# A change to a kernel

A Trainium2 kernel in raw Bass. Each change is traced through the code before it is run; then its result is given, and at the end why.

## The inputs

From the reference program:

~~~python
kernel_name = 'mk_decoder_preln_d4_seqx_r8_fec6e7'
~~~

The reference program's inputs, by name, type and shape:

~~~text
x: float32 [8, 256, 128]
ctx_1024: float32 [8, 512, 128]
mask_SxS2_bf1: bool [256, 512]
mask_BxS2_ik0: int32 [8, 512]
L0_attn_w_qkv: float32 [128, 3072]
L0_attn_w_out: float32 [1024, 128]
L0_attn_b_out: float32 [128]
L0_xattn_Wq: float32 [128, 128]
L0_xattn_bq: float32 [128]
L0_xattn_Wk: float32 [128, 128]
L0_xattn_bk: float32 [128]
L0_xattn_Wv: float32 [128, 128]
L0_xattn_bv: float32 [128]
L0_xattn_Wo: float32 [128, 128]
L0_xattn_bo: float32 [128]
L0_ffn_gate_w: float32 [8, 128]
L0_ffn_w13_weight: float32 [8, 512, 128]
L0_ffn_w2_weight: float32 [8, 128, 256]
L1_attn_Wq: float32 [128, 128]
L1_attn_bq: float32 [128]
L1_attn_Wk: float32 [128, 128]
L1_attn_bk: float32 [128]
L1_attn_Wv: float32 [128, 128]
L1_attn_bv: float32 [128]
L1_xattn_Wq: float32 [128, 128]
L1_xattn_bq: float32 [128]
L1_xattn_Wk: float32 [128, 128]
L1_xattn_bk: float32 [128]
L1_xattn_Wv: float32 [128, 128]
L1_xattn_bv: float32 [128]
L1_ffn_W_r: float32 [128, 128]
L1_ffn_W_k: float32 [128, 128]
L1_ffn_W_v: float32 [128, 128]
L1_ffn_mu_r: float32 [128]
L1_ffn_mu_k: float32 [128]
L2_attn_W_qkv: float32 [128, 384]
L2_attn_b_qkv: float32 [384]
L2_attn_W_proj: float32 [128, 128]
L2_attn_b_proj: float32 [128]
L2_xattn_Wq: float32 [128, 128]
L2_xattn_bq: float32 [128]
L2_xattn_Wk: float32 [128, 128]
L2_xattn_bk: float32 [128]
L2_xattn_Wv: float32 [128, 128]
L2_xattn_bv: float32 [128]
L2_xattn_Wo: float32 [128, 128]
L2_xattn_bo: float32 [128]
L2_ffn_clip_x: float32 [1]
L2_ffn_clip_down: float32 [1]
L2_ffn_w_gate: float32 [352, 128]
L2_ffn_w_up: float32 [352, 128]
L2_ffn_w_down: float32 [128, 352]
L3_attn_W_q: float32 [128, 128]
L3_attn_b_q: float32 [128]
L3_attn_W_k: float32 [128, 128]
L3_attn_b_k: float32 [128]
L3_attn_W_v: float32 [128, 128]
L3_attn_b_v: float32 [128]
L3_attn_W_o: float32 [128, 128]
L3_attn_b_o: float32 [128]
L3_xattn_Wq: float32 [128, 128]
L3_xattn_Wk: float32 [128, 128]
L3_xattn_Wv: float32 [128, 128]
L3_xattn_Wo: float32 [128, 128]
L3_xattn_Wg: float32 [128, 128]
L3_xattn_bg: float32 [128]
L3_ffn_qweights: int32 [6, 128, 128]
L3_ffn_scales: float32 [6, 128, 8]
L3_ffn_biases: float32 [6, 128]
L3_ffn_lora_a: float32 [6, 32, 128]
L3_ffn_lora_b: float32 [6, 128, 32]
L3_ffn_ln_gamma: float32 [3, 128]
L3_ffn_ln_beta: float32 [3, 128]
~~~

## The kernel

This version passes the check below. Parts that the changes do not touch are left out, as marked.

~~~python
from contextlib import ExitStack
import numpy as np
import concourse.bass as bass
from concourse import mybir
F32 = mybir.dt.float32
BF16 = mybir.dt.bfloat16
U8 = mybir.dt.uint8
I32 = mybir.dt.int32
ALU = mybir.AluOpType
ACT = mybir.ActivationFunctionType
X = mybir.AxisListType.X
ENG = mybir.EngineType
P = 128
B, S, SC, D = 8, 256, 512, 128
T = B * S
TC = B * SC
NT = 512
H, DH = 16, 8
PAIRS = H // 2
# ... lines 20 to 24 left out
NEG = -1e30
# ... lines 26 to 39 left out
class Signal:
    def __init__(self, ctx, nc, name):
        self.sem = ctx.enter_context(nc.semaphore(name))
        self.base = 0
    def at(self, n):
        return n + self.base
    def advance(self, n):
        self.base += n
class Signals(dict):
    def __init__(self, ctx, nc):
        self.ctx, self.nc = ctx, nc
# ... lines 51 to 53 left out
    def advance(self, **counts):
        for name, n in counts.items():
            self[name].advance(n)
class Core:
    pass
def setup(nc, ctx, io):
    c = Core()
    c.nc, c.io = nc, io
    def sb(name, shape, dt):
        return ctx.enter_context(nc.sbuf_tensor(name, shape, dt))
    c.xT = sb("xT", [P, T], F32)
    c.xn = sb("xn", [P, T], F32)
    c.mean_w = sb("mean_w", [P, P], F32)
    c.ident = sb("ident", [P, P], F32)
    c.ident_b = sb("ident_b", [P, P], BF16)
    c.consts = sb("consts", [P, CONST_W], F32)
    c.mask_b = sb("mask_b", [P, MASK_W], BF16)
    c.q_stack = [sb(f"q_stack{i}", [P, PAIRS, S], BF16) for i in range(2)]
    c.k_stack = [sb(f"k_stack{i}", [P, PAIRS, SC], BF16) for i in range(2)]
    c.v_pad = [sb(f"v_pad{i}", [P, SC // P, H, VW], F32) for i in range(2)]
    c.kmask_b = sb("kmask_b", [PAIRS, B * S], BF16)
    c.arena = sb("arena", [P, ARENA_W], F32)
# ... lines 76 to 79 left out
    c.sig = Signals(ctx, nc)
# ... lines 81 to 92 left out
NS = len(SHIFTS)
SU = 64
PAD = max(SHIFTS)
MASK_W = 2 * SC + 4 * S + 6 * P + 2 * NS * SU + B * SU
ARENA_W = 26 * 1024
class Carver:
    def __init__(self, c, start=0):
        self.c, self.at = c, start
    def f32(self, *shape):
        n = int(np.prod(shape))
        v = self.c.arena[:, self.at:self.at + n]
        self.at += n
        assert self.at <= ARENA_W, self.at
        return fold(v, shape)
    def bf16(self, *shape):
        n = int(np.prod(shape)) // 2
        v = self.c.arena[:, self.at:self.at + n].bitcast(BF16)
        self.at += n
        assert self.at <= ARENA_W, self.at
        return fold(v, shape)
def head_of(i):
    return 2 * (i // 2) + 1 - i % 2
def fold(v, shape):
    if len(shape) == 1:
        return v
    names = "abcdef"[:len(shape)]
    return v.rearrange(f"p ({' '.join(names)}) -> p {' '.join(names)}", **{n: k for n, k in zip(names, shape)})
def pairs(nc, engine, body):
# ... lines 121 to 163 stand in the diff
def norm_variance(c, pe, square, out):
    for j in range(4):
        mm = c_matmul(pe, out[:, j:j + 1], square[:, j * P:(j + 1) * P], c.mean_w[:, 0:1])
    return mm
def norm_spread(c, pe, rstd, out):
    for j in range(4):
        mm = c_matmul(pe, out[:, j * P:(j + 1) * P], rstd[:, j:j + 1].to_broadcast([P, P]), c.ident[:, :])
# ... lines 171 to 182 stand in the diff
        pe.wait_ge(g["ln_square"].sem, g["ln_square"].at(t + 1))
        norm_variance(c, pe, square[:, t, :], ps[:, 6 + t % 2, 0:4]).then_inc(g["ln_var"].sem, 1)
        if t:
            spread(t - 1)
        if follow and t > 1:
            follow(t - 2)
    spread(3)
    if follow:
        follow(2)
        follow(3)
def norm_act(c, act, centred, square, std, follow=None):
    g, ps = c.sig, c.ps
    def deviation(t):
        act.wait_ge(g["ln_var"].sem, g["ln_var"].at(t + 1))
        act.activation(std[:, 4 * t:4 * t + 4], ps[:, 6 + t % 2, 0:4], ACT.Sqrt,
                       bias=c.consts[:, C_EPS:C_EPS + 1]).then_inc(g["ln_std"].sem, 1)
    act.activation(c.small[:, NT:NT + 1], c.consts[:, C_EPS:C_EPS + 1], ACT.Sqrt)
    for t in range(4):
        act.wait_ge(g["ln_centred"].sem, g["ln_centred"].at(t + 1))
        act.activation(square[:, t, :], centred[:, t, :], ACT.Square).then_inc(g["ln_square"].sem, 1)
        if t:
            deviation(t - 1)
    if follow:
        follow(0)
    deviation(3)
    if follow:
        for t in range(1, 4):
            follow(t)
def norm_dve(c, dve, centred, std, rstd, padded=None):
    g, ps = c.sig, c.ps
    def invert(t):
        dve.wait_ge(g["ln_std"].sem, g["ln_std"].at(t + 1))
        dve.reciprocal(rstd[:, 4 * t:4 * t + 4], std[:, 4 * t:4 * t + 4]).then_inc(g["ln_rstd"].sem, 1)
    def scale(t):
        dve.wait_ge(g["ln_spread"].sem, g["ln_spread"].at(t + 1))
        if padded is None:
            mm = dve.tensor_tensor(c.xn[:, t * NT:(t + 1) * NT], centred[:, t, :], ps[:, t, :], ALU.mult)
        else:
            mm = dve.tensor_tensor(padded[:, 2 * t:2 * t + 2, 1:S + 1],
                                   centred[:, t, :].rearrange("p (b s) -> p b s", b=2),
                                   ps[:, t, :].rearrange("p (b s) -> p b s", b=2), ALU.mult)
        mm.then_inc(g["ln_scaled"].sem, 1)
    for t in range(4):
        dve.wait_ge(g["ln_mean"].sem, g["ln_mean"].at(t + 1))
        dve.tensor_tensor(centred[:, t, :], c.xT[:, t * NT:(t + 1) * NT], ps[:, t, :],
# ... lines 228 to 235 left out
def norm_advance(c):
    c.sig.advance(ln_mean=4, ln_centred=4, ln_square=4, ln_var=4, ln_std=4, ln_rstd=4, ln_spread=4, ln_scaled=4)
def norm_buffers(c, cv):
    return cv.f32(4, NT), cv.f32(4, NT), c.small[:, 0:16], c.small[:, 16:32]
def layer_norm(c, padded=None):
    centred, square, std, rstd = norm_buffers(c, Carver(c))
    with c.nc.Block() as block:
        @block.tensor
        def _(pe):
            norm_pe(c, pe, square, rstd)
        @block.scalar
        def _(act):
            norm_act(c, act, centred, square, std)
        @block.vector
# ... lines 250 to 255 stand in the diff
    NB = XI // P
    kexp = [cv.f32(NB, S) for _ in range(2)]
    w = cv.f32(4 * XI + 1)
    wq, wk = w[:, 0:XI], w[:, XI:2 * XI]
    wv, wo = fold(w[:, 2 * XI:3 * XI], (NB, P)), fold(w[:, 3 * XI:4 * XI], (NB, P))
    bo = w[:, 4 * XI:4 * XI + 1]
# ... lines 262 to 275 left out
    SCALE = XDH ** -0.5
    def heads(v):
        return v.rearrange("p (h d) -> p h d", h=XH)
    def steps(engine, body):
        body(0, 0, True, False)
        body(0, 1, True, True)
        with nc.Fori(1, B // 2, 1, engines=[engine]) as it:
# ... lines 283 to 297 stand in the diff
                    pool.wait_ge(g["q_recip"].sem, g["q_recip"].at(s * 2 + t + 1))
                    pool.tensor_tensor(heads(qtok[par][:, t, :]), heads(qtok[par][:, t, :]),
                                       qrec[t].unsqueeze(2).to_broadcast([P, XH, XDH]), ALU.mult).then_inc(g["q_soft"].sem, 1)
            steps(ENG.Pool, step)
        @block.tensor
        def _(pe):
            pe.wait_ge(g["weights_in"].sem, g["weights_in"].at(16))
            def step(it, par, front, back):
# ... lines 306 to 323 left out
                if back:
                    for u in range(4):
# ... lines 326 to 333 left out
                        for j in range(4):
                            mm = pe.transpose(ps[:, 4 + u % 2, j * P:(j + 1) * P],
                                              kexp[prv][:, 4 * q4 + j, t * P:(t + 1) * P], c.ident[:, :])
# ... lines 337 to 406 left out
        def _(dve):
            def step(it, par, front, back):
# ... lines 409 to 425 left out
                def q_sum(t):
                    dve.wait_ge(g["q_exp"].sem, g["q_exp"].at(s * 2 + t + 1))
                    dve.tensor_reduce(qsum[t], heads(qtok[par][:, t, :]), X, ALU.add).then_inc(g["q_sum"].sem, 1)
# ... lines 429 to 443 left out
                if back:
                    dve.wait_ge(g["k_recip"].sem, g["k_recip"].at(s))
                    for u in range(2):
                        dve.wait_ge(g["context"].sem, g["context"].at(b * 2 + u + 1))
                        cb = ps[:, 4 + u, :].rearrange("p (j d) -> p j d", j=4)
                        for r in (slice(0, 64), slice(64, 128)):
# ... lines 450 to 455 left out
                    q_max(0)
                    q_max(1)
                    q_sum(0)
                    q_sum(1)
                if back:
                    dve.wait_ge(g["out_proj"].sem, g["out_proj"].at(s))
                    xb = c.xT[:, bass.ds(b * S, S)]
# ... lines 463 to 470 stand in the diff
                 ("q_soft", 2), ("k_recip", 1)):
        g[n].advance(k * B)
W_Q, W_K, W_V = 0, P, 2 * P
W_BV, W_BQ, W_BK, W_BO = 3 * P, 4 * P, 4 * P + 1, 4 * P + 2
W_O = 4 * P + 4
W_G = W_O + P
W_BG = W_G + P
A_CTX = 8 * NT
A_SUMMED = 0
A_V = A_SUMMED + GROUPS * T
A_REST = A_V + (TC // P) * P
M_X, M_XT = 0, 2 * SC
M_CAUSAL = M_XT + 4 * S
M_SHIFT = M_CAUSAL + 6 * P
# ... lines 485 to 491 stand in the diff
    eng.dma_start(c.att_w[slot][:, 0:src.shape[1]], src).then_inc(c.sig[f"loaded{slot}"].sem, 16)
STORES = 16 * len(PRODUCTS)
def split_parts(c, nk):
    cv = Carver(c, ARENA_W - 3 * (T + B * nk) // 2)
    return cv.bf16(3, T), cv.bf16(3, B * nk)
def store_parts(c, eng, which, nk, t0, t1, sem):
    qpart, kpart = split_parts(c, nk)
    part, scratch, step = (qpart, c.q_scratch, 2 * S) if which == "q" else (kpart, c.k_scratch, 2 * nk)
    at = slice(t0 * step, t1 * step)
    for r, a, count in PRODUCTS:
# ... lines 502 to 505 left out
        eng.dma_start(scratch[:, r:r + count, at], src).then_inc(sem, 16)
def project(c, slot, nk, from_ctx, key_mask):
    nc, g, ps = c.nc, c.sig, c.ps
    w = c.att_w[slot]
    kv_src = c.arena[:, A_CTX:A_CTX + B * nk] if from_ctx else c.xn[:, :]
    rest = fold(c.arena[:, 0:4 * NT], (4, NT))
    qpart, kpart = split_parts(c, nk)
    vt = fold(c.arena[:, A_V:A_REST], (TC // P, P))
# ... lines 514 to 520 left out
    with nc.Block() as block:
        @block.sync
        def _(sp):
            sp.wait_ge(g["parts"].sem, g["parts"].at(PER))
            store_parts(c, sp, "q", nk, 0, 1, g["stored_first"].sem)
            store_parts(c, sp, "k", nk, 0, 1, g["stored_first"].sem)
            sp.wait_ge(g["stored_first"].sem, g["stored_first"].at(2 * STORES))
            for hf in range(2):
                load_stacks(c, sp, 0, hf, 0, 0, nk, 0 if key_mask else None)
        @block.tensor
        def _(pe):
            pe.wait_ge(g[f"loaded{slot}"].sem, g[f"loaded{slot}"].at(16))
# ... lines 533 to 554 left out
        def _(act):
            act.wait_ge(g[f"loaded{slot}"].sem, g[f"loaded{slot}"].at(16))
# ... lines 557 to 569 left out
        def _(dve):
            dve.wait_ge(g[f"loaded{slot}"].sem, g[f"loaded{slot}"].at(16))
            bv = w[:, W_BV:W_BV + P].unsqueeze(1)
            nv = 0
            for n, (x, part, at, u) in enumerate(units):
# ... lines 575 to 578 left out
                dve.scalar_tensor_tensor(rest[:, n % 4, :], ps[:, n % 4, :], w[:, bias:bias + 1],
                                         part[:, at[0], u * NT:(u + 1) * NT], ALU.add, ALU.subtract).then_inc(g["rest"].sem, 1)
# ... lines 581 to 594 left out
        def _(pool):
            for n, (x, part, at, u) in enumerate(units):
                s = slice(u * NT, (u + 1) * NT)
                pool.wait_ge(g["part1"].sem, g["part1"].at(n + 1))
                pool.tensor_tensor(part[:, at[2], s], rest[:, n % 4, :], part[:, at[1], s], ALU.subtract).then_inc(g["parts"].sem, 1)
    n, nv = len(units), NTI * NKU
    g.advance(qk_proj=n, v_proj=nv, part0=n, rest=n, part1=n, parts=n, v_kept=nv, stored_first=2 * STORES)
# ... lines 602 to 604 left out
def load_stacks(c, sp, par, hf, q_at, k_at, nk, key_mask_at=None):
    sem = c.sig[f"stacked{par}{hf}"].sem
    prs = slice(HALF * hf, HALF * hf + HALF)
    for e in range(2):
        for stack, scratch, at, m in ((c.q_stack, c.q_scratch, q_at, S), (c.k_stack, c.k_scratch, k_at, nk)):
            sp.dma_start(stack[par][64 * e:64 * e + ROW_MASK, prs, 0:m],
                         scratch[:, :, bass.ds(at, m)].rearrange("(q e d) r t -> e (d r) q t", e=2, d=DH)[e, :, prs, :]).then_inc(sem, 16)
        if key_mask_at is not None:
            sp.dma_start(c.k_stack[par][64 * e + ROW_MASK:64 * e + ROW_MASK + 1, prs, 0:nk],
                         c.kmask_b[prs, bass.ds(key_mask_at, S)]).then_inc(sem, 16)
class AttendBuffers:
    def __init__(self, c, wide):
# ... lines 617 to 619 left out
        cv = Carver(c, A_REST)
# ... lines 621 to 679 left out
def attend_pool(c, buf, pool, nch, causal=False):
    g = c.sig
    pool.memset(buf.ones, 1.0).then_inc(g["cleared"].sem, 1)
    pool.wait_ge(g["cleared"].sem, g["cleared"].at(1))
# ... lines 684 to 731 left out
def sum_waits(c, pe, grp, b, first, front, ready="probs"):
# ... lines 733 to 741 left out
def attend_wide(c, masked):
# ... lines 743 to 749 left out
    with nc.Block() as block:
        @block.sync
        def _(sp):
            attend_transfers(c, buf, sp, SC, False)
        @block.gpsimd
        def _(pool):
            attend_pool(c, buf, pool, nch)
# ... lines 757 to 864 left out
        def _(dve):
            def step(s):
                par = s % 2
                for n in range(NSCORE):
# ... lines 869 to 872 left out
                    if masked:
                        dve.tensor_tensor_reduce(buf.junk[t], ps[:, t, :], c.mask_b[:, M_X + t * SC:M_X + (t + 1) * SC], 1.0, FLOOR,
                                                 op0=ALU.add, op1=ALU.max, accum_out=out).then_inc(g["maxed"].sem, 1)
# ... lines 876 to 887 left out
    c.sig.advance(row_max=2 * B, cleared=1, scores=nscore * B, stored_q=STORES, stored_k1=STORES, stored_k2=STORES, stored_k3=STORES, maxed=nscore * B, negmax=2 * B, turned=2 * B, turned_out=2 * B,
                  logits=H * B, probs=H * B, summed=GROUPS * B, summed_out0=2 * B, summed_out1=2 * B, v_padded=B, max_rounded=2 * B,
                  max_placed0=32 * B, max_placed1=32 * B,
                  **{f"stacked{i}{j}": 16 * loads * B // 2 for i in range(2) for j in range(2)})
# ... lines 892 to 901 left out
        def _(sp):
            attend_transfers(c, buf, sp, S, key_mask)
        @block.gpsimd
        def _(pool):
            attend_pool(c, buf, pool, nch, True)
# ... lines 907 to 1049 left out
def shift_attention(c, slot, name):
# ... lines 1051 to 1053 left out
    cv = Carver(c)
# ... lines 1055 to 1062 left out
    centred, square, std, rstd = norm_buffers(c, Carver(c, norm_at))
# ... lines 1064 to 1079 left out
        at = PAD + SU * u - 2 * o
# ... lines 1081 to 1087 left out
    with nc.Block() as block:
        @block.sync
        def _(sp):
            load_weights(c, sp, slot, name)
        @block.gpsimd
        def _(pool):
            pool.memset(kp[:, :, 0:PAD], 0.0).then_inc(g["cleared"].sem, 1)
            pool.memset(vp[:, :, 0:PAD], 0.0).then_inc(g["cleared"].sem, 1)
            pool.memset(pick, 0.0).then_inc(g["cleared"].sem, 1)
            pool.wait_ge(g["cleared"].sem, g["cleared"].at(3))
            for j in range(B // 2):
                r = slice(32 * j, 32 * j + 32)
                pool.tensor_copy(pick[r, 2 * j:2 * j + 2, :],
                                 fold(c.consts[r, C_HEAD:C_HEAD + 2 * P], (2, P))).then_inc(g["picks"].sem, 1)
# ... lines 1102 to 1110 left out
            for u in range(NU):
                if u + 2 < NU:
                    multiply(u + 2)
                for p in added_pairs(u):
                    pv = pairs_out[u % 2][:, p, :, :, :]
                    pool.wait_ge(g["weighted"].sem, g["weighted"].at(weighted[u] + npairs(u) + p + 1))
                    pool.tensor_tensor(pv[:, 0, :, :], pv[:, 0, :, :], pv[:, 1, :, :], ALU.add).then_inc(g["added"].sem, 1)
        @block.tensor
        def _(pe):
            def project(t):
                if t == 0:
                    pe.wait_ge(g[f"loaded{slot}"].sem, g[f"loaded{slot}"].at(16))
# ... lines 1123 to 1201 left out
        def _(act):
            def keep(t):
                if t == 0:
                    act.wait_ge(g[f"loaded{slot}"].sem, g[f"loaded{slot}"].at(16))
# ... lines 1206 to 1218 left out
        def _(dve):
# ... lines 1220 to 1238 left out
            def divide(u):
# ... lines 1240 to 1243 left out
                dve.tensor_reduce(tot, e.rearrange("p o m -> p m o"), X, ALU.add).then_inc(g["summed"].sem, 1)
# ... lines 1245 to 1262 left out
            def residual(u):
                dve.wait_ge(g["out_proj"].sem, g["out_proj"].at(u + 1))
                x = fold(c.xT[:, :], (B, S))[:, :, SU * u:SU * (u + 1)]
                dve.scalar_tensor_tensor(x, ps[:, OB, :].rearrange("p (b n) -> p b n", b=B), w[:, BIAS + 3:BIAS + 4], x,
                                         ALU.add, ALU.add).then_inc(g["residual"].sem, 1)
            dve.wait_ge(g["cleared"].sem, g["cleared"].at(3))
# ... lines 1269 to 1288 left out
    g.advance(cleared=3, picks=4, qkv_kept=12, qkv_proj=12, scores=NU, pool_products=pool_products[-1],
              dve_products=dve_products[-1], weighted=weighted[NU], added=added[NU], less_max=NU, normed=NU, own_weighted=NU,
              own_spread=NU, spread=2 * NU, residual=NU, out_proj=NU, probs=NU, max_raw=NU, summed=NU, recip=NU)
    g[f"loaded{slot}"].advance(16)
def combine(c, slot, guard=False, gated=False):
# ... lines 1294 to 1296 left out
    cv = Carver(c, A_REST)
# ... lines 1298 to 1302 left out
    with nc.Block() as block:
# ... lines 1304 to 1345 left out
        def _(act):
            for t in TS:
                act.wait_ge(g["num"].sem, g["num"].at(t + 1))
                act.activation(num[:, t, :], ps[:, 1 + t % 2, :], ACT.Identity).then_inc(g["num_kept"].sem, 1)
            if gated:
                for t in TS:
                    act.wait_ge(g["gate_in"].sem, g["gate_in"].at(t + 1))
                    act.activation(gate[:, t, :], ps[:, 1 + t % 2, :], ACT.Sigmoid, bias=w[:, W_BG:W_BG + 1])\
                       .then_inc(g["gate_out"].sem, 1)
        @block.vector
        def _(dve):
            def add(t):
# ... lines 1358 to 1376 left out
        def _(pool):
            if gated:
                for t in TS:
                    pool.wait_ge(g["quotient"].sem, g["quotient"].at(t + 1))
                    pool.wait_ge(g["gate_out"].sem, g["gate_out"].at(t + 1))
                    pool.tensor_tensor(out[:, t, :], out[:, t, :], gate[:, t, :], ALU.mult).then_inc(g["divided"].sem, 1)
    g.advance(den=1, den_recip=1, num=NTI, num_kept=NTI, den_spread=NTI, quotient=NTI, out_proj=NTI, residual=NTI)
    if gated:
        g.advance(gate_in=NTI, gate_out=NTI, divided=NTI)
    if guard:
        g.advance(den_fixed=1)
TURN_COLS = 5 + 2 * B
class TurnedWeights:
    def __init__(self, c):
        cv = Carver(c, ARENA_W - 2 * B * P)
        self.turned = cv.f32(2, B, P)
        cv = Carver(c, ARENA_W - 2 * B * P - 4 * B * P - 5 * P)
        self.table = cv.f32(2, B, P)
        self.other = cv.f32(2, B, P)
        self.raw = cv.f32(5, P)
        self.cols = c.small[:, 704:704 + TURN_COLS]
        self.bias = [c.small[:, 736 + B * i:736 + B * i + B] for i in range(4)]
def fetch_turned(c, sp):
    g, tw = c.sig, TurnedWeights(c)
    sp.dma_start(tw.raw.rearrange("p a n -> p (a n)"), c.io["w_l1a"]).then_inc(g["turn_in"].sem, 16)
    sp.dma_start(tw.table.rearrange("p a i n -> p (a i n)"), c.io["rope"]).then_inc(g["turn_in"].sem, 16)
# ... lines 1403 to 1418 left out
def batch_attention(c):
    nc, g, ps = c.nc, c.sig, c.ps
    tw = TurnedWeights(c)
    cv = Carver(c)
# ... lines 1423 to 1430 left out
    centred, square, std, rstd = norm_buffers(c, Carver(c, norm_at))
# ... lines 1432 to 1438 left out
        at = slice(SU * u, SU * (u + 1))
# ... lines 1440 to 1442 left out
    with nc.Block() as block:
        @block.gpsimd
        def _(pool):
            pool.memset(kp[:, 0, :], 0.0).then_inc(g["cleared"].sem, 1)
            pool.memset(vp[:, 0, :], 0.0).then_inc(g["cleared"].sem, 1)
            pool.wait_ge(g["cleared"].sem, g["cleared"].at(2))
# ... lines 1449 to 1456 left out
            for u in range(NU):
                if u + 2 < NU:
                    multiply(u + 2)
                for p in range(ADDED):
                    pv = pairs_out[u % 2][p]
                    pool.wait_ge(g["weighted"].sem, g["weighted"].at((2 * u + 1) * NP + p + 1))
                    pool.tensor_tensor(pv[:, 0, :, :], pv[:, 0, :, :], pv[:, 1, :, :], ALU.add).then_inc(g["added"].sem, 1)
# ... lines 1464 to 1559 left out
        def _(dve):
# ... lines 1561 to 1574 left out
            def divide(u):
                e = soft[u % 2]
                dve.wait_ge(g["probs"].sem, g["probs"].at(u + 1))
                dve.tensor_reduce(total, e.rearrange("p o m -> p m o"), X, ALU.add).then_inc(g["summed"].sem, 1)
                dve.wait_ge(g["summed"].sem, g["summed"].at(2 * u + 1))
                dve.tensor_scalar(total, total, 1.0, None, ALU.add).then_inc(g["summed"].sem, 1)
# ... lines 1581 to 1598 left out
            dve.wait_ge(g["cleared"].sem, g["cleared"].at(2))
# ... lines 1600 to 1618 left out
    g.advance(turn_in=48, turn_made=12, cleared=2, qkv_kept=20, qkv_proj=12, scores=NU,
              pool_products=NU * (NP - 1), dve_products=NU, weighted=2 * NU * NP, added=ADDED * NU, less_max=NU, normed=NU,
              spread=2 * NU, residual=NU, out_proj=NU, probs=NU, max_raw=NU, summed=2 * NU, recip=NU)
def wide_head_attention(c, slot):
    nc, g, ps = c.nc, c.sig, c.ps
    w = c.att_w[slot]
    cv = Carver(c)
# ... lines 1626 to 1643 left out
    with nc.Block() as block:
        @block.sync
        def _(sp):
            def body(it):
                for par in range(2):
                    b = it * 2 + par
                    at = b * SC if isinstance(it, int) else sp.snap(b * SC)
                    if not isinstance(it, int):
                        wait_counted(c, sp, g["v_proj"].sem, g["v_proj"].at(b - 1))
                    sp.dma_start(csrc[par][:, :], c.io["ctxT"][:, bass.ds(at, SC)]).then_inc(g[f"src_in{par}"].sem, 16)
            pairs(nc, ENG.SP, body)
        @block.gpsimd
        def _(pool):
            def body(it):
                for par in range(2):
                    b = it * 2 + par
                    if not isinstance(it, int):
                        pool.wait_ge(g["v_proj"].sem, g["v_proj"].at(b - 1))
                    pool.tensor_copy(qsrc[par][:, :], c.xn[:, bass.ds(b * S, S)]).then_inc(g["staged"].sem, 1)
            pairs(nc, ENG.Pool, body)
        @block.tensor
        def _(pe):
            pe.wait_ge(g[f"loaded{slot}"].sem, g[f"loaded{slot}"].at(16))
# ... lines 1667 to 1741 left out
        def _(dve):
            def step(it, par, front, back):
# ... lines 1744 to 1756 left out
                if back:
                    dve.wait_ge(g["summed"].sem, g["summed"].at(s))
                    xb = c.xT[:, bass.ds(b * S, S)]
                    dve.tensor_tensor(xb, ps[:, 7, 0:S], xb, ALU.add).then_inc(g["residual"].sem, 1)
# ... lines 1761 to 1768 left out
    g.advance(staged=B, q_proj=B, k_proj=B, v_proj=B, q_kept=B, k_kept=B, v_kept=B, normed=2 * B, turned=2 * B,
              turned_out=2 * B, probs=2 * B, scores=2 * B, residual=B, summed=B, max_raw=2 * B, maxed=2 * B, recip=2 * B,
              src_in0=16 * B // 2, src_in1=16 * B // 2)
# ... lines 1772 to 1788 left out
def experts(c):
    nc, g, ps = c.nc, c.sig, c.ps
    cv = Carver(c)
# ... lines 1792 to 1811 left out
    with nc.Block() as block:
        @block.sync
        def _(sp):
            sp.dma_start(w[:, 0:NE], c.io["w_moe"][:, 0:NE]).then_inc(g["weights_in"].sem, 16)
            sp.dma_start(esel, c.io["esel"]).then_inc(g["weights_in"].sem, 16)
            sp.dma_start(w[:, NE:], c.io["w_moe"][:, NE:]).then_inc(g["experts_in"].sem, 16)
            fetch_turned(c, sp)
    layer_norm(c)
    with nc.Block() as block:
        @block.gpsimd
        def _(pool):
            pool.wait_ge(g["weights_in"].sem, g["weights_in"].at(32))
            pool.tensor_copy(esel_b, esel)
            turn_weights(c, pool)
            pool.wait_ge(g["experts_in"].sem, g["experts_in"].at(16))
        @block.tensor
        def _(pe):
            pe.wait_ge(g["weights_in"].sem, g["weights_in"].at(32))
            for t in range(TT):
                mm = pe.matmul(ps[:, 0, t * NE:(t + 1) * NE], c.xn[:, t * P:(t + 1) * P], w_gate, start=True, stop=True)
            mm.then_inc(g["scores"].sem, 1)
            pe.wait_ge(g["shares"].sem, g["shares"].at(1))
            for t in range(TT):
                mm = pe.transpose(ps[0:3 * NE, 1 + t // 8, :].bitcast(BF16)[:, t % 8 * P:(t % 8 + 1) * P],
                                  share_parts[:, t, :], c.ident_b[:, :])
            mm.then_inc(g["turned"].sem, 1)
        @block.scalar
        def _(act):
            act.wait_ge(g["maxed"].sem, g["maxed"].at(1))
            act.activation(e, lg, ACT.Exp).then_inc(g["probs"].sem, 1)
        @block.vector
        def _(dve):
            made = [0]
            def link(mm):
                made[0] += 1
                mm.then_inc(g["route_chain"].sem, 1)
                dve.wait_ge(g["route_chain"].sem, g["route_chain"].at(made[0]))
# ... lines 1849 to 1881 left out
    g.advance(weights_in=32, experts_in=16, scores=1, shares=1, turned=1, maxed=1, probs=1, route_chain=route_links[0])
    with nc.Block() as block:
# ... lines 1884 to 1930 left out
        def _(dve):
            def body(t):
# ... lines 1933 to 1942 left out
                dve.tensor_tensor(xt, ps[:, 7, :], xt, ALU.add).then_inc(g["residual"].sem, 1)
            tiles(nc, ENG.DVE, body)
        @block.gpsimd
        def _(pool):
            def body(t):
                first = isinstance(t, int)
                for n in range(U):
                    pool.wait_ge(g["gated"].sem, g["gated"].at(t * U + n + 1))
                    pool.wait_ge(g["share_out"].sem, g["share_out"].at(t * NE + n // 2 + 1))
                    pool.tensor_tensor(acts[n % 4][:, :], gated[n % 2][:, :], share_e[n // 2 % 2][:, :], ALU.mult)\
                        .then_inc(g["act_made"].sem, 1)
            tiles(nc, ENG.Pool, body)
    g.advance(share_in=NE * NTI, share_out=NE * NTI, gate=U * NTI, up=U * NTI, silu=U * NTI, gated=U * NTI,
              act_made=U * NTI, down=NTI, residual=NTI)
def token_shift_ffn(c):
    nc, g, ps = c.nc, c.sig, c.ps
    cv = Carver(c, 2 * 4 * NT)
# ... lines 1960 to 1965 left out
    with nc.Block() as block:
        @block.sync
        def _(sp):
            sp.dma_start(w, c.io["w_shift"]).then_inc(g["weights_in"].sem, 16)
        @block.gpsimd
        def _(pool):
            pool.memset(xpad[:, :, 0:1], 0.0).then_inc(g["cleared"].sem, 1)
    layer_norm(c, padded=xpad)
    with nc.Block() as block:
        @block.gpsimd
        def _(pool):
            for t in TS:
                cur, prev = xpad[:, 2 * t:2 * t + 2, 1:S + 1], xpad[:, 2 * t:2 * t + 2, 0:S]
                pool.tensor_tensor(two(step[:, t, :]), cur, prev, ALU.subtract).then_inc(g["shift_step"].sem, 1)
            for t in TS:
                pool.wait_ge(g["k_relu"].sem, g["k_relu"].at(t + 1))
                pool.tensor_tensor(k2[:, t, :], k[:, t, :], k[:, t, :], ALU.mult).then_inc(g["k_square"].sem, 1)
        @block.vector
        def _(dve):
            dve.wait_ge(g["weights_in"].sem, g["weights_in"].at(16))
# ... lines 1986 to 2000 left out
        def _(pe):
            pe.wait_ge(g["weights_in"].sem, g["weights_in"].at(16))
            for t in TS:
                pe.wait_ge(g["mixed"].sem, g["mixed"].at(t + 1))
                pe.matmul(ps[:, t, :], w[:, P:2 * P], xk[:, t, :], start=True, stop=True).then_inc(g["k_proj"].sem, 1)
                pe.matmul(ps[:, 4 + t, :], w[:, 0:P], xr[:, t, :], start=True, stop=True).then_inc(g["q_proj"].sem, 1)
            for t in TS:
                pe.wait_ge(g["k_square"].sem, g["k_square"].at(t + 1))
                pe.matmul(ps[:, t, :], w[:, 2 * P:3 * P], k2[:, t, :], start=True, stop=True).then_inc(g["down"].sem, 1)
        @block.scalar
        def _(act):
            for t in TS:
                act.wait_ge(g["k_proj"].sem, g["k_proj"].at(t + 1))
                act.activation(k[:, t, :], ps[:, t, :], ACT.Relu).then_inc(g["k_relu"].sem, 1)
                act.wait_ge(g["q_proj"].sem, g["q_proj"].at(t + 1))
                act.activation(r[:, t, :], ps[:, 4 + t, :], ACT.Sigmoid).then_inc(g["r_out"].sem, 1)
    g.advance(weights_in=16, cleared=1, shift_step=NTI, k_relu=NTI, k_square=NTI, mixed=NTI, down=NTI, r_out=NTI,
              gated=NTI, k_proj=NTI, q_proj=NTI)
def quantised_ffn(c):
    nc, g, ps = c.nc, c.sig, c.ps
    cv = Carver(c)
# ... lines 2022 to 2033 left out
    sig = sm[:, 24:26]
# ... lines 2035 to 2052 left out
    def spread_max(pe, which, ready, n):
        pe.wait_ge(ready.sem, ready.at(n))
        pe.transpose(ps[0:1, 7, 0:P], amax[:, which:which + 1], c.ident[:, :]).then_inc(g["max_turned"].sem, 1)
# ... lines 2056 to 2058 left out
    with nc.Block() as block:
        @block.sync
        def _(sp):
            sp.dma_start(w, c.io["w_quant"]).then_inc(g["weights_in"].sem, 16)
            sp.dma_start(clip, c.io["clips"]).then_inc(g["weights_in"].sem, 16)
    layer_norm(c)
    with nc.Block() as block:
        @block.scalar
        def _(act):
            act.wait_ge(g["weights_in"].sem, g["weights_in"].at(32))
            act.activation(sig, clip, ACT.Sigmoid).then_inc(g["clip_sig"].sem, 1)
        @block.vector
        def _(dve):
# ... lines 2072 to 2074 left out
            dve.wait_ge(g["weights_in"].sem, g["weights_in"].at(32))
# ... lines 2076 to 2101 left out
        def _(pe):
            spread_max(pe, 0, g["x_max"], 1)
            pe.wait_ge(g["w_quant"].sem, g["w_quant"].at(1))
            for i in range(3):
                for a in range(NB):
                    mm = pe.transpose(ps[:, i, :].bitcast(BF16)[:, a * P:(a + 1) * P], wq[:, i, a * P:(a + 1) * P],
                                      c.ident_b[:, :])
                mm.then_inc(g["turned"].sem, 1)
    g.advance(quant_chain=chain_n[0], weights_in=32, clip_sig=1, x_max=1, w_quant=1, x_quant=NTI, turned=3)
# ... lines 2111 to 2114 left out
        def _(pe):
            def body(t):
                first = isinstance(t, int)
                x = xq[:, bass.ds(t * NT, NT)]
                for n in range(U):
                    if not first:
                        pe.wait_ge(g["gated"].sem, g["gated"].at((t - 1) * U + n + 1))
                    pe.matmul(ps[:, n, :], wT[:, 0, n * P:(n + 1) * P], x, start=True, stop=True).then_inc(g["gate"].sem, 1)
                    pe.matmul(ps[:, U + n, :], wT[:, 1, n * P:(n + 1) * P], x, start=True, stop=True).then_inc(g["up"].sem, 1)
            tiles(nc, ENG.PE, body)
        @block.scalar
        def _(act):
            def body(t):
                for n in range(U):
                    act.wait_ge(g["gate"].sem, g["gate"].at(t * U + n + 1))
                    act.activation(h[:, n, bass.ds(t * NT, NT)], ps[:, n, :], ACT.Silu, scale=up_scale[:, n:n + 1])\
                       .then_inc(g["silu"].sem, 1)
            tiles(nc, ENG.Activation, body)
# ... lines 2133 to 2145 left out
    g.advance(gate=U * NTI, up=U * NTI, silu=U * NTI, gated=U * NTI, h_max=U * NTI)
    with nc.Block() as block:
        @block.vector
        def _(dve):
            link = linker(dve)
            dve.tensor_reduce(amax[:, 1:2], hmax, X, ALU.max).then_inc(g["x_max"].sem, 1)
            tensor_scale(dve, link, 1)
            dve.tensor_scalar(down_scale, wscale[:, 6:7], scale[:, 1:2], None, ALU.mult).then_inc(g["h_scale"].sem, 1)
        @block.tensor
        def _(pe):
            spread_max(pe, 1, g["x_max"], 1)
    g.advance(quant_chain=chain_n[0], x_max=1, h_scale=1, max_turned=2, max_top=2, max_spread=2)
    magic = c.consts[:, C_MAGIC:C_MAGIC + 1].to_broadcast([P, NT])
    with nc.Block() as block:
        @block.scalar
        def _(act):
            def body(t):
                for n in range(U):
                    hb = h[:, n, bass.ds(t * NT, NT)]
                    act.activation(hb, hb, ACT.Identity, scale=rec[:, 1:2], bias=c.consts[:, C_MAGIC:C_MAGIC + 1])\
                       .then_inc(g["h_rounded"].sem, 1)
            tiles(nc, ENG.Activation, body)
        @block.vector
        def _(dve):
            def body(t):
                for n in range(U):
                    hb = h[:, n, bass.ds(t * NT, NT)]
                    dve.wait_ge(g["h_rounded"].sem, g["h_rounded"].at(t * U + n + 1))
                    dve.tensor_scalar(hb, hb, MAGIC - 128.0, MAGIC + 127.0, ALU.max, ALU.min).then_inc(g["h_clipped"].sem, 1)
                dve.wait_ge(g["down"].sem, g["down"].at(t + 1))
                xt = c.xT[:, bass.ds(t * NT, NT)]
                dve.scalar_tensor_tensor(xt, ps[:, 0, :], down_scale, xt, ALU.mult, ALU.add).then_inc(g["residual"].sem, 1)
            tiles(nc, ENG.DVE, body)
        @block.gpsimd
        def _(pool):
            def body(t):
                for n in range(U):
                    pool.wait_ge(g["h_clipped"].sem, g["h_clipped"].at(t * U + n + 1))
                    pool.tensor_tensor(hq[:, n, bass.ds(t * NT, NT)], h[:, n, bass.ds(t * NT, NT)], magic, ALU.subtract).then_inc(g["h_quant"].sem, 1)
            tiles(nc, ENG.Pool, body)
# ... lines 2186 to 2196 left out
    g.advance(h_rounded=U * NTI, h_clipped=U * NTI, h_quant=U * NTI, down=NTI, residual=NTI)
def lora_ffn(c):
    nc, g, ps = c.nc, c.sig, c.ps
    cv = Carver(c)
# ... lines 2201 to 2208 left out
    std, rstd = c.small[:, 0:16], c.small[:, 16:32]
    TS = range(NTI)
    with nc.Block() as block:
        @block.sync
        def _(sp):
            sp.dma_start(qw.bitcast(I32), c.io["qweights"]).then_inc(g["weights_in"].sem, 16)
            sp.dma_start(qs, c.io["qscales"]).then_inc(g["weights_in"].sem, 16)
            sp.dma_start(lab[0:LR, :, :], c.io["lora"]).then_inc(g["weights_in"].sem, 16)
            sp.dma_start(cols, c.io["lora_cols"]).then_inc(g["weights_in"].sem, 16)
    layer_norm(c)
    with nc.Block() as block:
        @block.vector
        def _(dve):
            dve.wait_ge(g["weights_in"].sem, g["weights_in"].at(64))
            dve.tensor_scalar(y[:, 0:2, :].rearrange("p a n -> p (a n)")[:, 0:NL * P], qw.bitcast(I32), 1.0 / 7.5, -1.0,
                              ALU.mult, ALU.add).then_inc(g["made"].sem, 1)
            dve.wait_ge(g["made"].sem, g["made"].at(1))
            yy = y[:, 0:2, :].rearrange("p a n -> p (a n)")[:, 0:NL * P].rearrange("p (a n) -> p a n", n=LG)
            dve.tensor_tensor(yy, yy, qs.unsqueeze(2).to_broadcast([P, NL * P // LG, LG]), ALU.mult).then_inc(g["made"].sem, 1)
# ... lines 2228 to 2231 left out
        def _(pe):
            pe.wait_ge(g["weights_in"].sem, g["weights_in"].at(64))
            pe.wait_ge(g["made"].sem, g["made"].at(2))
# ... lines 2235 to 2241 left out
    g.advance(weights_in=64, made=2, turned=2)
    with nc.Block() as block:
        @block.tensor
        def _(pe):
            def spread(n, t):
                pe.wait_ge(g["ln_rstd"].sem, g["ln_rstd"].at(n + t + 1))
                norm_spread(c, pe, rstd[:, 4 * t:4 * t + 4], ps[:, 4 + t, :]).then_inc(g["ln_spread"].sem, 1)
            for blk in range(3):
# ... lines 2250 to 2255 left out
                for t in TS:
                    pe.wait_ge(g["y_kept"].sem, g["y_kept"].at(n + t + 1))
                    pe.matmul(ps[:, 4 + t, :], c.mean_w[:, :], y[:, t, :], start=True, stop=True).then_inc(g["ln_mean"].sem, 1)
# ... lines 2259 to 2268 left out
        def _(act):
            def deviation(n, t):
                act.wait_ge(g["ln_var"].sem, g["ln_var"].at(n + t + 1))
                act.activation(std[:, 4 * t:4 * t + 4], ps[:, t, 0:4], ACT.Sqrt,
                               bias=c.consts[:, C_EPS:C_EPS + 1]).then_inc(g["ln_std"].sem, 1)
# ... lines 2274 to 2290 left out
        def _(dve):
            def invert(n, t):
                dve.wait_ge(g["ln_std"].sem, g["ln_std"].at(n + t + 1))
                dve.reciprocal(rstd[:, 4 * t:4 * t + 4], std[:, 4 * t:4 * t + 4]).then_inc(g["ln_rstd"].sem, 1)
            for blk in range(3):
# ... lines 2296 to 2307 left out
                for t in TS:
                    dve.wait_ge(g["down"].sem, g["down"].at(n + t + 1))
                    xt = c.xn[:, t * NT:(t + 1) * NT]
                    dve.scalar_tensor_tensor(xt, ps[:, t, :], cols[:, 2 * blk + 1:2 * blk + 2], xt, ALU.add, ALU.add) \
                      .then_inc(g["residual"].sem, 1)
                    if blk == 2:
                        dve.wait_ge(g["residual"].sem, g["residual"].at(n + t + 1))
                        xt = c.xT[:, t * NT:(t + 1) * NT]
                        dve.tensor_tensor(xt, xt, c.xn[:, t * NT:(t + 1) * NT], ALU.add).then_inc(g["x_final"].sem, 1)
        @block.sync
        def _(sp):
            for t in TS:
                sp.wait_ge(g["x_final"].sem, g["x_final"].at(t + 1))
                sp.dma_start(c.io["out"][:, t * NT:(t + 1) * NT], c.xT[:, t * NT:(t + 1) * NT]).then_inc(g["stored"].sem, 16)
            sp.wait_ge(g["stored"].sem, g["stored"].at(16 * NTI))
def fetch(c, slot, name, ctx_keys=0):
    with c.nc.Block() as block:
        @block.sync
        def _(sp):
            load_weights(c, sp, slot, name)
            if ctx_keys:
                n = 2 * ctx_keys
                src = c.io["ctxT"].rearrange("p (b s) -> p b s", b=B)
                for t in range(B // 2):
                    sp.dma_start(fold(c.arena[:, A_CTX + t * n:A_CTX + (t + 1) * n], (2, ctx_keys)),
                                 src[:, 2 * t:2 * t + 2, 0:ctx_keys]).then_inc(c.sig[f"ctx_in{t}"].sem, 16)
def narrow_attention(c, slot, name, ctx_keys=0, mask=None, key_mask=False, **how):
    fetch(c, slot, name, ctx_keys)
    layer_norm(c)
    project(c, slot, ctx_keys or S, bool(ctx_keys), key_mask)
    if ctx_keys == SC:
        attend_wide(c, mask is not None)
    else:
        attend_short(c, key_mask)
    combine(c, slot, **how)
# ... lines 2343 to 2349 stand in the diff
        batch_attention(c)
        fetch(c, 0, "w_l1x")
        layer_norm(c)
        wide_head_attention(c, 0)
        token_shift_ffn(c)
        shift_attention(c, 1, "w_l2a")
        narrow_attention(c, 0, "w_l2x", ctx_keys=SC)
# ... lines 2357 to 2362 left out
def head_order():
    return np.array([head_of(i) * DH + d for i in range(H) for d in range(DH)])
# ... lines 2365 to 2370 left out
        cols.append((np.eye(P, dtype=np.float32) if wo is None else wo)[heads])
# ... lines 2372 to 2382 left out
def swapped(v):
    return v.reshape(*v.shape[:-1], H, 2, DH // 2)[..., ::-1, :].reshape(v.shape)
# ... lines 2385 to 2387 left out
def rope_tables():
    ar = np.arange(0, DH, 2, dtype=np.float32)
    theta = np.float32(1.0) / (np.power(np.float32(10000.0), ar) / np.float32(DH))
# ... lines 2391 to 2412 left out
def kernel(**a):
# ... lines 2414 to 2419 left out
    masks = [mask[0:P], mask[P:S]] + [t(mask)[i * P:(i + 1) * P] for i in range(SC // P)]
# ... lines 2421 to 2473 left out
    io, placed = {}, {}
    for name, v in arrays.items():
        v = placed[f"in_{name}"] = np.ascontiguousarray(v)
        io[name] = nc.dram_tensor(f"in_{name}", v.shape, mybir.dt.from_np(v.dtype), kind="ExternalInput").ap()
    io["out"] = nc.dram_tensor("out", (P, T), F32, kind="ExternalOutput").ap()
# ... lines 2479 to 2481 left out
~~~

## The check

Each version is built for the chip and then run in the instruction-level simulator with its race detector on. The run must end, and the outputs must be finite and agree with the reference within bounds. A version can fail by a data race, a semaphore race, a deadlock, NaN or inf, wrong values, a read of memory that it has not written, or a refusal by the build. The simulator fills memory that was never written with NaN and refuses most reads of bytes that still belong to an earlier tile. The race detector takes semaphore waits and drains, with what follows from them, as order. Queue order serves between TensorE's matmuls and transposes, except in the row-tile case below; on another engine it does not order a compute instruction's write after an earlier compute instruction's read, whatever the distance. It also counts as data races, when nothing orders them, two engines on one PSUM bank and 32-partition quadrant, reads included; two matmuls from different row tiles of one tiling mode into one bank and quadrant; and two Pool instructions in which different Q7 cores both read or both write the same 16 partitions, the cores being counted from each operand's start partition. A wait on an engine's compute instruction covers its earlier compute instructions. Most reads of SBUF or PSUM bytes last written under another tensor's name are refused, padding included.

## Change 1, to the kernel above

~~~diff
--- before.py
+++ after.py
@@ -121,43 +121,6 @@
     body(0)
     with nc.Fori(1, B // 2, 1, engines=[engine]) as it:
         body(it)
-def preload(c):
-    nc, g = c.nc, c.sig
-    kmask = c.arena[0:PAIRS, 0:B * S].bitcast(I32)
-    mask_u8 = c.arena[:, B * S:B * S + MASK_W // 4].bitcast(U8)
-    with nc.Block() as block:
-        @block.sync
-        def _(sp):
-            sp.dma_start(c.xT[:, :], c.io["xT"]).then_inc(g["loaded"].sem, 16)
-            sp.dma_start(c.consts[:, :], c.io["consts"]).then_inc(g["loaded"].sem, 16)
-            sp.dma_start(mask_u8, c.io["masks"]).then_inc(g["loaded"].sem, 16)
-            sp.dma_start(kmask, c.io["kmask"]).then_inc(g["loaded"].sem, 16)
-        @block.vector
-        def _(dve):
-            dve.memset(c.mean_w[:, :], 1.0 / D).then_inc(g["made"].sem, 1)
-            for i in range(2):
-                dve.memset(c.q_stack[i][:, :, :], 1.0).then_inc(g["made"].sem, 1)
-                dve.memset(c.k_stack[i][:, :, :], 1.0).then_inc(g["made"].sem, 1)
-            dve.wait_ge(g["loaded"].sem, g["loaded"].at(64))
-            dve.tensor_scalar(c.mask_b[:, :], mask_u8, -1.0, -NEG, ALU.add, ALU.mult).then_inc(g["made"].sem, 1)
-            dve.tensor_copy(c.ident[:, :], c.consts[:, 1:1 + P]).then_inc(g["made"].sem, 1)
-            dve.tensor_copy(c.ident_b[:, :], c.consts[:, 1:1 + P]).then_inc(g["made"].sem, 1)
-            dve.tensor_scalar(c.kmask_b[:, :], kmask, 0.0, NEG, ALU.is_equal, ALU.mult).then_inc(g["made"].sem, 1)
-            dve.wait_ge(g["made"].sem, g["made"].at(5))
-            for i in range(2):
-                dve.tensor_scalar(c.k_stack[i][:, :, :], c.k_stack[i][:, :, :], c.consts[:, 0:1], None,
-                                  ALU.mult).then_inc(g["made"].sem, 1)
-        @block.gpsimd
-        def _(pool):
-            for i in range(2):
-                pool.memset(c.v_pad[i][:, :, :, :], 0.0).then_inc(g["cleared"].sem, 1)
-            pool.wait_ge(g["cleared"].sem, g["cleared"].at(2))
-            for i in range(2):
-                pool.memset(c.v_pad[i][:, :, :, DH:DH + 1], 1.0).then_inc(g["cleared"].sem, 1)
-            pool.wait_ge(g["cleared"].sem, g["cleared"].at(4))
-    g["loaded"].advance(64)
-    g["made"].advance(11)
-    g["cleared"].advance(4)
 def keep_clock(c, pe, n, bank=7, width=NT):
     for _ in range(n):
         pe.matmul(c.ps[:, bank, 0:width], c.ident_b[:, :], c.mask_b[:, 0:width], start=True, stop=True, skip_group_check=True)
@@ -171,12 +134,14 @@
     return mm
 def c_matmul(pe, out, lhsT, rhs):
     return pe.matmul(out, lhsT, rhs, start=True, stop=True, skip_group_check=True)
-def norm_pe(c, pe, square, rstd, follow=None):
+def norm_pe(c, pe, square, rstd, follow=None, arrive=None):
     g, ps = c.sig, c.ps
     def spread(t):
         pe.wait_ge(g["ln_rstd"].sem, g["ln_rstd"].at(t + 1))
         norm_spread(c, pe, rstd[:, 4 * t:4 * t + 4], ps[:, t, :]).then_inc(g["ln_spread"].sem, 1)
     for t in range(4):
+        if arrive:
+            arrive(t)
         pe.matmul(ps[:, t, :], c.mean_w[:, :], c.xT[:, t * NT:(t + 1) * NT],
                   start=True, stop=True).then_inc(g["ln_mean"].sem, 1)
     for t in range(4):
@@ -250,6 +215,66 @@
         def _(dve):
             norm_dve(c, dve, centred, std, rstd, padded)
     norm_advance(c)
+class FirstLoads:
+    def __init__(self, c):
+        cv = Carver(c, ARENA_W - B * S - MASK_W // 4)
+        self.kmask = cv.f32(B * S)[0:PAIRS, :].bitcast(I32)
+        self.masks = cv.f32(MASK_W // 4).bitcast(U8)
+def begin(c, w_lin):
+    nc, g = c.nc, c.sig
+    first = FirstLoads(c)
+    centred, square, std, rstd = norm_buffers(c, Carver(c))
+    with nc.Block() as block:
+        @block.sync
+        def _(sp):
+            for t in range(4):
+                at = slice(t * NT, (t + 1) * NT)
+                sp.dma_start(c.xT[:, at], c.io["xT"][:, at]).then_inc(g[f"x_in{t}"].sem, 16)
+                if t == 1:
+                    sp.dma_start(c.consts[:, :], c.io["consts"]).then_inc(g["consts_in"].sem, 16)
+            sp.dma_start(w_lin, c.io["w_lin"]).then_inc(g["weights_in"].sem, 16)
+            sp.dma_start(first.masks, c.io["masks"]).then_inc(g["loaded"].sem, 16)
+            sp.dma_start(first.kmask, c.io["kmask"]).then_inc(g["loaded"].sem, 16)
+        @block.tensor
+        def _(pe):
+            def arrive(t):
+                if t == 0:
+                    pe.wait_ge(g["mean_made"].sem, g["mean_made"].at(1))
+                pe.wait_ge(g[f"x_in{t}"].sem, g[f"x_in{t}"].at(16))
+            norm_pe(c, pe, square, rstd, arrive=arrive)
+        @block.scalar
+        def _(act):
+            act.wait_ge(g["consts_in"].sem, g["consts_in"].at(16))
+            norm_act(c, act, centred, square, std)
+        @block.vector
+        def _(dve):
+            dve.memset(c.mean_w[:, :], 1.0 / D).then_inc(g["mean_made"].sem, 1)
+            dve.wait_ge(g["consts_in"].sem, g["consts_in"].at(16))
+            dve.tensor_copy(c.ident[:, :], c.consts[:, 1:1 + P])
+            dve.tensor_copy(c.ident_b[:, :], c.consts[:, 1:1 + P])
+            norm_dve(c, dve, centred, std, rstd)
+        @block.gpsimd
+        def _(pool):
+            for i in range(2):
+                pool.memset(c.v_pad[i][:, :, :, :], 0.0).then_inc(g["cleared"].sem, 1)
+            for i in range(2):
+                pool.memset(c.q_stack[i][:, :, :], 1.0).then_inc(g["made"].sem, 1)
+            pool.wait_ge(g["cleared"].sem, g["cleared"].at(2))
+            for i in range(2):
+                pool.memset(c.v_pad[i][:, :, :, DH:DH + 1], 1.0).then_inc(g["made"].sem, 1)
+    norm_advance(c)
+    g.advance(x_in0=16, x_in1=16, x_in2=16, x_in3=16, consts_in=16, mean_made=1, cleared=2, made=4)
+def make_masks(c, pool):
+    g, first = c.sig, FirstLoads(c)
+    for i in range(2):
+        pool.memset(c.k_stack[i][:, :, :], 1.0).then_inc(g["made"].sem, 1)
+    pool.wait_ge(g["loaded"].sem, g["loaded"].at(32))
+    pool.tensor_scalar(c.mask_b[:, :], first.masks, -1.0, -NEG, ALU.add, ALU.mult).then_inc(g["made"].sem, 1)
+    pool.tensor_scalar(c.kmask_b[:, :], first.kmask, 0.0, NEG, ALU.is_equal, ALU.mult).then_inc(g["made"].sem, 1)
+    pool.wait_ge(g["made"].sem, g["made"].at(4))
+    for i in range(2):
+        pool.tensor_scalar(c.k_stack[i][:, :, :], c.k_stack[i][:, :, :], c.consts[:, 0:1], None,
+                           ALU.mult).then_inc(g["made"].sem, 1)
 def linear_attention(c):
     nc, g, ps = c.nc, c.sig, c.ps
     cv = Carver(c)
@@ -283,15 +308,13 @@
             body(it, 0, True, True)
             body(it, 1, True, True)
         body(B // 2, 0, False, True)
-    with nc.Block() as block:
-        @block.sync
-        def _(sp):
-            sp.dma_start(w, c.io["w_lin"]).then_inc(g["weights_in"].sem, 16)
-    layer_norm(c)
+    assert cv.at <= ARENA_W - B * S - MASK_W // 4
+    begin(c, w)
     with nc.Block() as block:
         @block.gpsimd
         def _(pool):
             pool.memset(cbd[:, :, :], 0.0).then_inc(g["cleared"].sem, 1)
+            make_masks(c, pool)
             def step(it, par, front, back):
                 s = it * 2 + par
                 for t in range(2 if front else 0):
@@ -463,8 +486,7 @@
                     dve.scalar_tensor_tensor(xb, ps[:, 7, 0:S], bo, xb, ALU.add, ALU.add).then_inc(g["residual"].sem, 1)
             dve.wait_ge(g["cleared"].sem, g["cleared"].at(1))
             steps(ENG.DVE, step)
-    g["weights_in"].advance(16)
-    g["cleared"].advance(1)
+    g.advance(weights_in=16, cleared=1, loaded=32, made=6)
     for n, k in (("staged", 1), ("k_proj", 4), ("q_proj", 2), ("k_turned", 4), ("context", 2), ("through", 2), ("fold", 1),
                  ("out_proj", 1), ("k_exp", 4), ("q_exp", 2), ("k_max", 4), ("q_max", 2), ("q_less_max", 2), ("q_sum", 2),
                  ("q_recip", 2), ("k_kept", 4), ("context_kept", 2), ("through_kept", 2), ("folded", 1), ("residual", 1),
@@ -485,7 +507,7 @@
 M_EARLIER = M_SHIFT + 2 * NS * SU
 def wait_counted(c, eng, sem, value):
     if not isinstance(value, int):
-        eng.wait_ge(c.sig["loaded"].sem, 64)
+        eng.wait_ge(c.sig["loaded"].sem, 32)
     eng.wait_ge(sem, value)
 def load_weights(c, eng, slot, name):
     src = c.io[name]
@@ -2343,7 +2365,6 @@
 def decoder(nc, io):
     with ExitStack() as ctx:
         c = setup(nc, ctx, io)
-        preload(c)
         linear_attention(c)
         narrow_attention(c, 0, "w_l0x", ctx_keys=SC, mask="given")
         experts(c)
~~~

### Trace

1. The hunks in order.
 - `preload` goes: the loads of `xT`, `consts`, masks and kmask, the DVE builds of `mean_w`, `ident`, `ident_b`, `mask_b`, `kmask_b` and the stacks, the Pool fills of `v_pad`, and the advances `loaded` 64, `made` 11, `cleared` 4.
 - `norm_pe` gains `arrive`, called before each mean matmul (banks 0 to 3).
 - New `FirstLoads` (arena tail), `begin` (semaphores `x_in0..3`, `consts_in`, `mean_made`, `cleared`, `made`) and `make_masks` on Pool.
 - `linear_attention`: an assert on `cv.at`, `begin(c, w)` for the load block and `layer_norm`, and `make_masks` after the `cbd` memset.
 - Its end advances `weights_in=16, cleared=1, loaded=32, made=6`.
 - `wait_counted` waits for 32, not 64.
 - `decoder` drops `preload(c)`.

2. Waits that went with `preload`: `loaded` 64, `made` 5, `cleared` 2 and 4. Each buffer needs a writer now. `xT`, `consts`: SP in `begin`. `mean_w`, `ident`, `ident_b`: DVE in `begin`. `q_stack`, `v_pad`: Pool in `begin`. `k_stack`, `mask_b`, `kmask_b`: Pool in `make_masks`. None is left without a writer.

3. PE in `begin`. For t=0: `pe.wait_ge(g["mean_made"].sem, ...at(1))`, then `x_in0` at 16, then a matmul of `mean_w` with `xT[:, 0:512]`. For t=2: `x_in2` at 16, columns 1024:1536. For t=3: `x_in3`, 1536:2048. Each load has its own semaphore and moves only its slice. The Trainium skill's page on DMA says only the full 16 means all data landed, and that two DMAs in flight sharing one semaphore can fill each other's count. Separate semaphores avoid that here.

4. Does DVE read `xT` before it lands? `norm_dve` first waits `ln_mean` at t+1. PE raises that with the matmul issued after its wait on `x_in{t}`, so the DMA precedes the DVE read by transitivity. The question closes on `arrive(t)` standing before the matmul.

5. `ident` is copied on DVE without an increment, yet PE reads it in `norm_spread`. PE waits `ln_rstd`, raised by a DVE reciprocal issued after both copies, and a wait on an engine's compute instruction covers its earlier compute instructions. The copies themselves follow DVE's `consts_in` wait at 16. `norm_variance` reads `mean_w`, which PE has waited for.

6. ACT: `consts_in` at 16, then the Sqrt on `consts[:, C_EPS]`. Its squares wait `ln_centred`. No ACT operand precedes its writer. `consts_in` has a single DMA and two engines waiting for the full count, so no other increment can meet it.

7. Cycles? SP issues all loads with no wait. DVE raises `mean_made` before waiting `consts_in`, so PE starts. DVE's later wait needs only SP. `norm_act` and `norm_dve` proceed as in `layer_norm`. No cycle.

8. Pool in `begin`: two `v_pad` memsets raise `cleared` to 2, two `q_stack` memsets raise `made` to 2, then `wait cleared at(2)`, then the ones columns raise `made` to 4. The write after write on `v_pad` is covered by the wait. The advances `cleared=2, made=4` match. The closing writes have no wait of their own; their order comes from the Block end. The same ordering is needed in `token_shift_ffn`, where Pool reads `xpad` at once after `layer_norm` with no wait, so the passing code establishes that compute of one Block precedes the next.

9. DMAs that outlive `begin`'s block: `w_lin`, masks, kmask. PE's printed `weights_in` wait at(16) covers w, and Pool waits `loaded` at(32), base 0, two DMAs of 16: 32 exactly. `xT` and `consts` were waited for inside the block, so the next block's users, including Pool's read of `consts[:, 0:1]`, come after them.

10. Arena overlap. `norm_buffers(c, Carver(c))` takes 2 * 4 * 512 = 4096 floats, 0:4096. The old order loaded w before `layer_norm` used the same 0:4096 and then read w, so w lies above it; its address is unchanged. `FirstLoads` starts at 26624 - 2048 - MASK_W // 4. With NS shifts MASK_W is 3328 + 128 NS, so the start is 23744 - 32 NS, and it ends exactly at 26624, which the Carver's assert allows. MASK_W is a multiple of 4, so the u8 view has MASK_W columns as before.

11. May linear attention's own buffers reach that tail while the loads or Pool's reads are live? `assert cv.at <= ARENA_W - B * S - MASK_W // 4` compares the same boundary after the carves. Lines 262 to 275 hold other carves, so the total cannot be formed; a larger total would stop the build rather than race. After the block, the `fetch` for the next layer may reuse the tail because Pool's reads are finished.

12. `make_masks` counts. Base of `made` is 4. `k_stack` memsets: 1, 2. `mask_b`: 3. `kmask_b`: 4. `wait made at(4)`, that is 8 raw, reached by Pool's own increments only. Then the two in-place scalings: 5, 6. Advance `made=6` agrees. The scalings read `k_stack` after that wait. All operands start at partition 0, so each Q7 core keeps to the same 16 partitions in every instruction. `cbd`'s `cleared` has base 2 and count 1; DVE's `cleared at(1)` can be met only by that memset.

13. Legality on Pool: the inputs are u8, int32 and bf16 in SBUF, the outputs bf16 in SBUF, and the scalar is `[P, 1]` fp32. No PSUM operand appears, which is what the Trainium skill's PSUM page forbids to GpSimd. The skill does not say whether `is_equal` in a Pool `tensor_scalar` is refused, so a small risk stays. Values: (1-1)*1e30 = 0 and (0-1)*1e30 = -1e30, as before; kmask is compared with 0 in the same form.

14. Does anything in the linear block read `mask_b`, `kmask_b` or `k_stack` while Pool writes them? The printed lines use `kexp`, `qtok`, `c.ident`, `c.xT` and PSUM. `keep_clock` reads `mask_b` in a matmul, but no call to it in this function is printed; lines 306 to 323 and 337 to 406 are left out. The first printed user of the masks is `attend_wide`, in a later block.

15. `wait_counted`: raw `loaded` is 32 for good after `begin`. A remaining 64 would hang; the line now reads 32. `made` in `lora_ffn` uses `at`, with base 10 instead of 11, matching 4+6 real increments. `cleared` stands at 3 after the linear block instead of 5, matching 2+1.

16. Weighing: no count, order or initial write is found wrong. The riskiest new access is Pool's read of `first.masks` in the arena during linear attention, closed by `pool.wait_ge(g["loaded"].sem, g["loaded"].at(32))` and the assert on `cv.at`. What remains is the unseen carve total, unseen readers of `mask_b`, and Pool's `is_equal`. The forecast is a pass.

Verdict before the run: it passes the check (chance of passing: 82 in 100).

### Result

The version passed the check. It also gave the right result on a Trainium2 chip.

## Why change 1 passed

A near version deadlocked:

~~~text
DeadlockException: Deadlock detected!
simulate(): machine quiescent with 7 timeline(s) still parked — deadlock:
  The program has branches, so an instruction said to be still to come may never run.
  Core 0: SP is stuck at I-16687 (FusedRegOps, just before kernel.py:1675): loaded (Sem106) is 32 and must be >= 64. Everything found on this core that adds to it has run; SP I-59 (DMACopy, kernel.py:237) is the last in program order.
  Core 0: PL is stuck at I-16691 (FusedRegOps, just before kernel.py:1684): v_proj (Sem150) is 10 and must be >= 11. PE I-6337 (Matmult, kernel.py:1708) would add 1, but comes 8 instructions after I-6325, where PE is stuck; 17 more instructions would add to it.
[cut]
~~~

From that version to this one:

~~~diff
--- before.py
+++ after.py
@@ -508,5 +508,5 @@
 def wait_counted(c, eng, sem, value):
     if not isinstance(value, int):
-        eng.wait_ge(c.sig["loaded"].sem, 64)
+        eng.wait_ge(c.sig["loaded"].sem, 32)
     eng.wait_ge(sem, value)
 def load_weights(c, eng, slot, name):
~~~

The new code splits what used to be four DMAs on `loaded` (xT, consts, masks, kmask: 4 × 16 = 64). `xT` now signals `x_in0` to `x_in3`, `consts` signals `consts_in`, and only masks and kmask still raise `loaded`, to 2 × 16 = 32. `wait_counted` waits for a raw total on that semaphore, not an `at(...)` value, whenever its value is not an int. It is called far from the edit, as in the SP loop of `wide_head_attention`, so its constant had to follow the new total. `eng.wait_ge(c.sig["loaded"].sem, 32)` does.

The near version kept 64. Its message names SP with "loaded (Sem106) is 32 and must be >= 64", and says every instruction that adds to it has run. SP then never issues the next `ctxT` load. Pool's park on `v_proj` at 10 of 11 follows, likely because PE lacks that source; the message does not name PE's wait.

The deciding rule, that a wait above the sum of all increments never ends, comes from the code's counts and the message. Some of the other moved accesses hold by waits in the changed code: `arrive` before each mean matmul, `loaded` `at(32)` before Pool reads the masks, and `made` `at(4)` before the in-place scaling of `k_stack`.

The trace in hindsight. The forecast was right. Step 15 decided it: "A remaining 64 would hang; the line now reads 32", which is what the near run shows. Recounted: `loaded` 32, `made` 4 + 6 = 10 against 11 before, `cleared` 2 + 1 = 3 against 5, tail start 23744 - 32 NS. The pass settles step 13's doubt over Pool's `is_equal`, and step 11's unseen carves, since the assert held in the build. Step 14 rested on left-out lines for readers of `mask_b`; the race detector found none in conflict. Step 8 inferred the order at a Block's end from `token_shift_ffn`, not from a skill page.

To carry over. When a change moves DMAs off a shared semaphore, recount its total and search for every wait that uses a raw constant on it, including helpers called in much later loops, since `advance` does not correct those.
